# A change to a kernel

A Trainium2 kernel in raw Bass. Each change is traced through the code before it is run; then its result is given, and at the end why.

## The inputs

From the reference program:

~~~python
kernel_name = 'mk_vit_tower_d1_tok_img4096_r4_0917ee'
_drawn_inputs = setup_inputs
def setup_inputs(seed: int=0):
    np.random.seed(seed)
    _w = jnp.asarray
    def _rec_inputs():
        import jax
        import jax.numpy as jnp
        _rk = jax.random.key(seed)
        x = -0.0064186 + 0.999588 * jax.random.normal(jax.random.fold_in(_rk, 1), (64, 128, 64, 2), jnp.float32)
        return x
    x = _rec_inputs()
    def _L0_tok_setup():
        import jax, jax.numpy as jnp
        import numpy as np
        import math
        H, N, C, L_VAL = (128, 64, 1, 1024)
        EPS = 1e-07
        def _reciprocal(x, epsilon):
            xc = jnp.conj(x)
            return xc / (x * xc + epsilon)
        key = jax.random.key(seed)
        k1, k2, k3 = jax.random.split(key, 3)
        log_dt = math.log(0.001) + jax.random.uniform(k1, (H,), dtype=jnp.float32) * (math.log(0.1) - math.log(0.001))
        log_dt = jnp.tile(log_dt[:, None], (1, 2))
        lam_im = jax.random.normal(k2, (N,), dtype=jnp.float32)
        Lambda = jnp.stack([-0.5 * jnp.ones((N,), jnp.float32), lam_im], axis=-1)
        W = jax.random.normal(k3, (C, H, N, 2), dtype=jnp.float32)
        return {'log_dt': log_dt, 'Lambda': Lambda, 'W': W, 'L': L_VAL}
    _L0_tok_all = _L0_tok_setup()
    _L0_tok_in = {k: v for k, v in _L0_tok_all.items() if k in ('log_dt', 'Lambda')}
    del _L0_tok_all
    def _L0_attn_setup():
        import jax, jax.numpy as jnp
        import numpy as np
        import math
        FACTOR = 1
        key = jax.random.key(seed)
        x = jax.random.normal(key, (8, 128, 1024), dtype=jnp.float32)
        return {'x': x}
    _L0_attn_all = _L0_attn_setup()
    _L0_attn_in = {k: v for k, v in _L0_attn_all.items() if k in ()}
    del _L0_attn_all
    def _L0_ffn_setup():
        import jax, jax.numpy as jnp
        import numpy as np
        import math
        B, S, IN, OUT = (4, 512, 1024, 1024)
        E, R, K = (8, 64, 128)
        SCALE = 64.0 / 64.0
        MULTIPLIER = 1.0
        key = jax.random.key(seed)
        ks = jax.random.split(key, 6)
        return {'x': jax.random.normal(ks[0], (B, S, IN), jnp.float32), 'W_org': jax.random.normal(ks[1], (OUT, IN), jnp.float32) * 0.02, 'lora_down': jax.random.normal(ks[2], (E, IN, R), jnp.float32) * 0.02, 'lora_up': jax.random.normal(ks[3], (E, R, OUT), jnp.float32) * 0.02, 'lora_keys': jax.random.normal(ks[4], (E, K), jnp.float32), 'Wq': jax.random.normal(ks[5], (K, IN), jnp.float32) * 0.02}
    _L0_ffn_all = _L0_ffn_setup()
    _L0_ffn_in = {k: v for k, v in _L0_ffn_all.items() if k in ('W_org', 'lora_down', 'lora_up', 'lora_keys', 'Wq')}
    del _L0_ffn_all
    return {'x': x, 'L0_tok_log_dt': _L0_tok_in['log_dt'], 'L0_tok_Lambda': _L0_tok_in['Lambda'], 'L0_ffn_W_org': _L0_ffn_in['W_org'], 'L0_ffn_lora_down': _L0_ffn_in['lora_down'], 'L0_ffn_lora_up': _L0_ffn_in['lora_up'], 'L0_ffn_lora_keys': _L0_ffn_in['lora_keys'], 'L0_ffn_Wq': _L0_ffn_in['Wq']}
def setup_inputs(seed=0):
    import zlib
    import numpy as np
    out = dict(_drawn_inputs(seed))
    spreads = {}
    factors = {'L0_ffn_lora_keys': 8.0, 'L0_ffn_Wq': 8.0}
    for name, (base, spread) in spreads.items():
        noise = np.random.default_rng([zlib.crc32(name.encode()), seed]).standard_normal(out[name].shape)
        drawn = base * np.exp(spread * noise) if base else spread * noise
        out[name] = jnp.asarray(drawn.astype(out[name].dtype))
    for name, factor in factors.items():
        out[name] = (out[name] * factor).astype(out[name].dtype)
    return out
~~~

## The kernel

This version passes the check below. Parts that the changes do not touch are left out, as marked.

~~~python
from contextlib import ExitStack
import numpy as np
import concourse.bass as bass
from concourse import mybir
F32 = mybir.dt.float32
F16 = mybir.dt.float16
U32 = mybir.dt.uint32
I32 = mybir.dt.int32
ALU = mybir.AluOpType
ACT = mybir.ActivationFunctionType
AX = mybir.AxisListType.X
P = 128
# ... lines 13 to 15 left out
L = 1024
HALF = L // 2
PARTS = 4
PART = L // PARTS
E, R, KEY = 8, 64, 128
ER = E * R
IC = L // P
RC = ER // P
WH = IC // 2
Q = 256
M = 257
MS = 258
ROW = 2 * L
LN_EPS = 1e-5
REC_EPS = 1e-7
TOP = 2.0 ** 13
# ... lines 32 to 37 stand in the diff
GROW, SIGN, LOWER, UPPER, NLOWER, PHASE, SHIFT = range(7)
def split16(a):
    hi = a.astype(np.float16)
    return hi, (a - hi.astype(np.float64)).astype(np.float16)
def dft_constants():
# ... lines 43 to 50 left out
    fwd = np.concatenate([re_even, re_odd, im_even, im_odd]).reshape(8, P, Q).transpose(1, 0, 2)
    m = np.arange(M)[None]
    weight = np.where(even.T == HALF, 1.0, 2.0)
    inv = np.concatenate([weight * np.cos(w * (even.T * m % L)), 2 * np.cos(w * (odd.T * m % L))])
    inv = np.pad(inv, ((0, 0), (0, MS - M))).reshape(4, P, MS).transpose(1, 0, 2)
    return np.stack(split16(fwd), 1), np.stack(split16(inv), 1)
def vit_tower(nc, wre, wim, log_dt, lam, w_org, down, up, keys, wq, fwd_c, inv_c, eye, out):
    with ExitStack() as ctx:
        def sb(name, shape, dt=F32):
            return ctx.enter_context(nc.sbuf_tensor(name, shape, dt))
        k_rows = nc.dram_tensor("k_rows", (NT * H, L), F32, kind="Internal").ap()
        by_half = k_rows.rearrange("(c h) (a b) -> a c h b", c=NT, a=2)
        out_rows = out.rearrange("c h l -> (c h) l")
# ... lines 64 to 73 stand in the diff
        s2 = sb("s2", [P, PARTS, H])
        pos = sb("pos", [P, PART])
        side = sb("side", [P, SHIFT + PARTS])
        half = sb("half", [P, WH, L])
        half_loaded = ctx.enter_context(nc.semaphore("half_loaded"))
        tables(nc, locals())
# ... lines 80 to 86 stand in the diff
    down, up, keys, wq, log_dt, lam = (v[k] for k in ("down", "up", "keys", "wq", "log_dt", "lam"))
    with ExitStack() as ctx:
        def sb(name, shape, dt=F32):
            return ctx.enter_context(nc.sbuf_tensor(name, shape, dt))
        def sem(name):
            return ctx.enter_context(nc.semaphore(name))
        wf = sb("wf", [P, IC, L])
        df = sb("df", [P, IC, ER])
# ... lines 95 to 109 stand in the diff
        zneg = sb("zneg", [P, 2, H])
# ... lines 111 to 118 left out
        wk = [sb(f"wk{i}", [P, 2, H]) for i in range(6)]
# ... lines 120 to 138 stand in the diff
        funcs_ready = sem("funcs_ready")
        pos_ready = sem("pos_ready")
        block = ctx.enter_context(nc.Block())
        @block.sync
        def _(sp):
# ... lines 144 to 148 left out
            sp.dma_start(wf[:, :, :], w_chunks).then_inc(w_loaded, 16)
            sp.dma_start(df[:, :, :], down.rearrange("(c p) o -> p c o", p=P)).then_inc(down_loaded, 16)
            sp.dma_start(uf[:, :, :], up.rearrange("(c p) o -> p c o", p=P)).then_inc(up_loaded, 16)
            sp.dma_start(ident[:, :], v["eye"]).then_inc(const_loaded, 16)
            sp.dma_start(fwd[:, :, :, :], v["fwd_c"]).then_inc(const_loaded, 16)
            sp.dma_start(inv[:, :, :, :], v["inv_c"]).then_inc(const_loaded, 16)
            sp.dma_start(half[:, :, :], w_chunks[:, 0:WH]).then_inc(half_loaded, 16)
            sp.wait_ge(const_loaded, 48)
        @block.tensor
        def _(pe):
            pe.wait_ge(wq_loaded, 32)
            for c in range(IC):
                last = nc.tensor.matmul(ps_kq[:, c * E:(c + 1) * E], wqf[:, c * P:(c + 1) * P], keysf[:, :],
# ... lines 162 to 168 stand in the diff
            nc.gpsimd.iota(pos[:, :], [[1, PART]], base=0, channel_multiplier=0,
                           allow_small_or_imprecise_dtypes=True).then_inc(pos_ready, 1)
            nc.gpsimd.memset(ones[:, :], 1.0).then_inc(fills_ready, 1)
            nc.gpsimd.memset(one_half[:, :], 0.5).then_inc(fills_ready, 1)
            pool.wait_ge(fills_ready, 2)
            pool.wait_ge(total_copied, 1)
            nc.gpsimd.tensor_tensor(root[:, :], total[:, :], one_half[:, :], ALU.pow).then_inc(root_ready, 1)
        @block.scalar
        def _(act):
            act.wait_ge(small_loaded, 48)
            nc.scalar.activation(dt[:, :, :], dt[:, :, :], ACT.Exp).then_inc(dt_ready, 1)
            act.wait_ge(args_ready, 1)
            nc.scalar.activation(th[:, :, :], tin[:, :, :], ACT.Tanh).then_inc(funcs_ready, 1)
# ... lines 182 to 198 stand in the diff
            def ts(out, in0, a, b=None, op0=ALU.mult, op1=ALU.bypass):
                return V.tensor_scalar(out, in0, a, b, op0, op1)
# ... lines 201 to 279 left out
            for a in range(PARTS):
# ... lines 281 to 292 left out
                V.scalar_tensor_tensor(s2[:, a], q[1][:, :], side[:, NLOWER:NLOWER + 1], q[3][:, :], ALU.mult, ALU.subtract)
                dve.drain()
            dve.wait_ge(total_ready, 1)
            ts(total[:, :], ps_sums[:, :], 2.0 ** -80, None, ALU.max).then_inc(total_copied, 1)
# ... lines 297 to 318 stand in the diff
    w16, scale, half, half_loaded = v["w16"], v["scale"], v["half"], v["half_loaded"]
    w_chunks = v["w_org"].rearrange("(c p) o -> p c o", p=P)
    HG = HB // 2
    with ExitStack() as ctx:
        def sb(name, shape, dt=F32):
            return ctx.enter_context(nc.sbuf_tensor(name, shape, dt))
        def sem(name):
            return ctx.enter_context(nc.semaphore(name))
# ... lines 327 to 337 left out
        ps = ctx.enter_context(nc.psum_tensor("ps_k", [P, HB, HALF], F32))
# ... lines 339 to 358 left out
        def has(r, u, off):
            return not isinstance(r, int) or 2 * r + u + off >= 0
        def upto(eng, sm, r, u, off, per=1, short=0):
            if isinstance(r, int):
                if 2 * r + u + off >= 0:
                    eng.wait_ge(sm, per * (2 * r + u + off + 1) - short)
            else:
                eng.wait_ge(sm, r * (2 * per) + per * (u + off + 1) - short)
# ... lines 367 to 418 left out
        def _(act):
# ... lines 420 to 425 left out
            def body(r, u):
                upto(act, par_ready, r, u, 0)
                upto(act, wave_ready, r, u, -2)
                for j in range(HB):
                    last = nc.scalar.activation(amp[:, u, j], pos[:, :], ACT.Exp, scale=zrb[:, u, j:j + 1])
# ... lines 431 to 481 left out
        def _(pe):
            def body(r, u):
                upto(pe, wp_ready, r, u, 0)
                upto(pe, wave_ready, r, u, 0)
                for j in range(HB):
                    if j % HG == 0:
                        upto(pe, copied, r, u, -1, HB, HB - HG - j)
                    for q in range(2):
                        last = nc.tensor.matmul(ps[:, j, q * PART:(q + 1) * PART],
                                                wp[:, u, j, q].rearrange("p a c -> p (a c)"), wav[:, u, j],
                                                start=True, stop=True)
                    if j % HG == HG - 1:
# ... lines 494 to 500 stand in the diff
    copies = [t.rearrange("(h w n) o -> w h (n o)", h=H, w=2) for t in twice]
    with ExitStack() as ctx:
        def sb(name, shape, dt=F32):
            return ctx.enter_context(nc.sbuf_tensor(name, shape, dt))
        def sem(name):
            return ctx.enter_context(nc.semaphore(name))
        u16 = sb("u16", [P, 2, RC, L], F16)
# ... lines 508 to 512 left out
        foT = sb("foT", [P, 2, 8, P], F16)
        sq = sb("sq", [P, 2, HALF])
        pw = sb("pw", [P, HALF])
        pT = sb("pT", [P, 2, 4, P], F16)
        osb = sb("osb", [P, M])
        cb = sb("cb", [P, HALF + 1])
        gb = sb("gb", [P, GATHERS, L])
        x2 = sb("x2", [P, 2, L])
        x2n = sb("x2n", [P, L])
        xT = sb("xT", [P, 2, 2, IC, P], F16)
# ... lines 523 to 528 stand in the diff
        st = sb("st", [P, 12])
        mv = sb("mv", [P, 2])
        st2 = sb("st2", [P, 12])
        mv2 = sb("mv2", [P, 2])
        c1 = sb("c1", [P, 2, 2])
        n1 = sb("n1", [P, 2, 2])
        nk = sb("nk", [P, 2])
        c2 = sb("c2", [P, 2])
        n2 = sb("n2", [P, 2])
        mhalf = sb("mhalf", [P, 1])
        m8 = sb("m8", [P, 8])
        i8 = sb("i8", [P, 8], U32)
        lag = sb("lag", [P, GATHERS], U32)
        mir = sb("mir", [P, 3])
        own = sb("own", [P, 2])
        notown = sb("notown", [P, 2])
        keep = sb("keep", [P, 4])
        idx = sb("idx", [P, GATHERS], U32)
        rowbase = sb("rowbase", [P, 1], U32)
        val = sb("val", [P, 6])
        nv0 = sb("nv0", [P, 1])
        e6 = sb("e6", [P, 6])
        wsum = sb("wsum", [P, 1])
        rsum = sb("rsum", [P, 2])
        wf = sb("wfac", [P, 2, 8])
        tr = ctx.enter_context(nc.psum_tensor("tr", [P, 2, 512], F32))
# ... lines 555 to 561 stand in the diff
        out_stored = [sem(f"out_stored{u}") for u in range(2)]
        down_loaded = sem("down_loaded")
        w_hi, w_lo, down_hi, down_lo, up_hi, up_lo = (
            sem(n) for n in ("w_hi", "w_lo", "down_hi", "down_lo", "up_hi", "up_lo"))
        const_ready = sem("const_ready")
# ... lines 567 to 573 stand in the diff
        down_st = gb[:, 0:RC, :].rearrange("p a b -> p (a b)").rearrange("p (c o) -> p c o", c=IC)
        block = ctx.enter_context(nc.Block())
        FIRST, LOOP = -3, (1, 30)
        def steps(eng, step, first=FIRST):
# ... lines 578 to 584 left out
        def at(r, u, i):
            return isinstance(r, int) and 2 * r + u == i
        def has(r, u, off):
            return not isinstance(r, int) or 0 <= 2 * r + u + off < NT
        def upto(eng, name, r, u, off, per=1):
            sm = S[name]
            if isinstance(r, int):
                if 2 * r + u + off >= 0:
                    eng.wait_ge(sm, per * (2 * r + u + off + 1))
            else:
                eng.wait_ge(sm, r * (2 * per) + per * (u + off + 1))
# ... lines 596 to 603 left out
        def _(sp):
            def number(r, mult, add):
                return mult * r + add if isinstance(r, int) else sp.snap(r * mult + add)
            def step(r, u):
# ... lines 608 to 622 left out
                if has(r, u, 1):
                    if has(r, u, -1):
                        sp.wait_ge(out_stored[tm], st_need)
                    sp.dma_start(x2[:, t1], k_rows[bass.ds(row1, H), :]).then_inc(base_loaded[t1], 16)
                if has(r, u, 3):
                    for copy in range(2):
                        if has(r, u, 1):
                            sp.wait_ge(S["x2_ready"], gone_need)
# ... lines 631 to 637 left out
            sp.dma_start(half[:, :, :], up.rearrange("(c p) o -> p c o", p=P)).then_inc(half_loaded, 16)
# ... lines 639 to 643 left out
        def _(pool):
            G = nc.gpsimd
            G.memset(mean_of[:, :], 1.0 / H).then_inc(const_ready, 1)
            G.memset(mhalf[:, :], -0.5).then_inc(const_ready, 1)
# ... lines 648 to 659 stand in the diff
                    dma_upto(pool, doubled, r, u, 1, 32)
                    upto(pool, "x2_ready", r, u, 0)
                    upto(pool, "vals_ready", r, u, 1)
                    G.tensor_tensor(idx[:, :], lag[:, :], rowbase[:, :].broadcast_to([P, GATHERS]), ALU.add)
                    pool.drain()
# ... lines 665 to 670 stand in the diff
                        .then_inc(S["fold_odd1"], 1)
                    upto(pool, "fold_odd1", r, u, 3)
                    upto(pool, "t1_done", r, u, 1)
                    lo, hi = odd[:, 1:Q + 1], odd[:, HALF - 1:Q - 1:-1]
                    G.tensor_tensor(fo[:, a, 2], lo, hi, ALU.subtract).then_inc(S["fold_odd"], 1)
                    G.tensor_tensor(fo[:, a, 3], lo, hi, ALU.add).then_inc(S["fold_odd"], 1)
                if has(r, u, 2):
                    upto(pool, "t2_done", r, u, 1)
                    upto(pool, "sq_done", r, u, 2)
                    G.tensor_tensor(pw[:, :], sq[:, 0], sq[:, 1], ALU.add).then_inc(S["p_ready"], 1)
                if has(r, u, 1):
                    upto(pool, "stats2", r, u, 1)
                    G.tensor_tensor(n2[:, 0:1], c2[:, 0:1], mhalf[:, :], ALU.pow).then_inc(S["rstd2"], 1)
                    upto(pool, "rstd2", r, u, 1)
                    G.tensor_tensor(n2[:, 1:2], c2[:, 1:2], n2[:, 0:1], ALU.mult).then_inc(S["norm2"], 1)
            steps(pool, step)
        @block.scalar
        def _(act):
            A = nc.scalar.activation
            act.wait_ge(half_loaded, 32)
# ... lines 691 to 696 stand in the diff
                    upto(act, "fold_even", r, u, 2)
                    upto(act, "fold_odd1", r, u, 2)
                    A(xn[:, :], kt[:, a], ACT.Identity, scale=n1[:, a, 0:1], bias=n1[:, a, 1:2]).then_inc(S["xn_ready"], 1)
# ... lines 700 to 711 stand in the diff
                    A(foT[:, 0].rearrange("p c h -> p (c h)"), tr[:, :, :].rearrange("p a b -> p (a b)"), ACT.Copy)\
# ... lines 713 to 719 stand in the diff
                    upto(act, "wf_ready", r, u, 1)
                    dma_upto(act, base_loaded, r, u, 1)
                    A(x2[:, t], x2[:, t], ACT.Identity, scale=wf[:, t, 6:7], bias=wf[:, t, 7:8])\
                        .then_inc(S["acc0_done"], 1)
                if has(r, u, 2):
                    upto(act, "p_ready", r, u, 1)
                    upto(act, "f_done", r, u, 2)
                    A(sq[:, :, :], fe[:, :, :], ACT.Square, scale=1.0 / 32).then_inc(S["sq_done"], 1)
                if has(r, u, 0):
                    upto(act, "acc_done", r, u, -1)
                    upto(act, "h_tr", r, u, 0)
                    A(hT[:, 0].rearrange("p c h -> p (c h)"), tr[:, 1], ACT.Copy).then_inc(S["hT_hi"], 1)
                if has(r, u, 2):
                    upto(act, "i_done", r, u, 1)
                    upto(act, "t2_done", r, u, 2)
                    A(pT[:, 0].rearrange("p c h -> p (c h)"), tr[:, 0], ACT.Copy).then_inc(S["pT_hi"], 1)
                if at(r, u, -2):
                    act.wait_ge(half_loaded, 48)
                    A(u16[:, 0], half[:, :, :], ACT.Copy, scale=scale[:, 2:3]).then_inc(up_hi, 1)
                if has(r, u, 1):
# ... lines 740 to 742 left out
                    A(x2n[:, :], x2[:, t], ACT.Identity, scale=n2[:, 0:1], bias=n2[:, 1:2]).then_inc(S["x2n_ready"], 1)
                if has(r, u, 2):
                    upto(act, "corr_done", r, u, 1)
                    upto(act, "i_done", r, u, 2)
                    A(osb[:, :], fe[:, 1, 0:M], ACT.Copy).then_inc(S["o_copied"], 1)
                if has(r, u, 1):
# ... lines 749 to 751 left out
                    A(xT[:, t, 0].rearrange("p c h -> p (c h)"), tr[:, :, :].rearrange("p a b -> p (a b)"), ACT.Copy)\
                        .then_inc(S["xT_hi"], 1)
            steps(act, step)
        @block.vector
        def _(dve):
            V = nc.vector
# ... lines 758 to 763 stand in the diff
                    stt(w16[:, 1, WH + c], half[:, c], scale[:, 0:1], w16[:, 0, WH + c], ALU.mult, ALU.subtract)\
                        .then_inc(w_lo, 1)
            dve.wait_ge(const_ready, 3)
            def stats(src, st_, mv_, c_, name):
                V.bn_stats(st_[:, 0:6], src[:, 0:512])
                V.bn_stats(st_[:, 6:12], src[:, 512:1024])
                dve.drain()
                V.bn_aggr(mv_[:, :], st_[:, :])
                dve.drain()
# ... lines 773 to 783 stand in the diff
                    dve.drain()
                if has(r, u, 3):
                    a = (u + 3) % 2
                    dma_upto(dve, k_loaded, r, u, 3)
                    stats(kt[:, a], st, mv, c1[:, a], "stats1")
# ... lines 789 to 825 stand in the diff
                    dve.drain()
                    V.tensor_tensor(rsum[:, 1:2], rsum[:, 0:1], nk[:, 0:1], ALU.mult)
                    dve.drain()
                    ts(wf[:, t, 0:6], e6[:, :], rsum[:, 1:2])
                    ts(wf[:, t, 6:7], e6[:, 5:6], rsum[:, 1:2], 1.0, ALU.mult, ALU.add)
# ... lines 831 to 843 stand in the diff
                    V.tensor_tensor(evn[:, 1:HALF], xn[:, 1:HALF], xn[:, L - 1:HALF:-1], ALU.add)
                    V.tensor_copy(evn[:, 0:HALF + 1:HALF], xn[:, 0:HALF + 1:HALF])
# ... lines 846 to 849 left out
                    V.tensor_tensor(fo[:, a, 1], lo, hi, ALU.subtract)
                    dve.drain().then_inc(S["even_folded"], 1)
                if at(r, u, -3):
                    w_low(range(WH // 2, WH))
# ... lines 854 to 888 stand in the diff
                    V.tensor_tensor(xT[:, t, 1].rearrange("p c h -> p (c h)"), tr[:, :, :].rearrange("p a b -> p (a b)"),
                                    xT[:, t, 0].rearrange("p c h -> p (c h)"), ALU.subtract).then_inc(S["xT_lo"], 1)
            steps(dve, step)
        @block.tensor
# ... lines 893 to 904 stand in the diff
                    for a, b in PASSES:
                        for o in range(2):
                            m = mm(acc[:, o], x[:, a, c], w16[:, b, c, o * 512:(o + 1) * 512],
# ... lines 908 to 936 left out
            def step(r, u):
                x = xT[:, u]
                if at(r, u, 0):
                    pe.wait_ge(down_lo, 1)
                    pe.wait_ge(w_lo, WH)
# ... lines 942 to 957 stand in the diff
                    upto(pe, "foT_lo", r, u, 2)
                    upto(pe, "corr_done", r, u, 1)
                    forward().then_inc(S["f_done"], 1)
                if has(r, u, 0):
# ... lines 962 to 965 left out
                    transposes(tr[:, 1], hs[:, :], RC).then_inc(S["h_tr"], 1)
                if has(r, u, 2):
                    upto(pe, "p_ready", r, u, 2)
                    transposes(tr[:, 0], pw[:, :], 4).then_inc(S["t2_done"], 1)
                if has(r, u, 0):
                    base(x, range(5, IC)).then_inc(S["base_done"], 1)
# ... lines 972 to 975 left out
                if has(r, u, 0):
                    upto(pe, "hT_lo", r, u, 0)
                    if at(r, u, 0):
                        pe.wait_ge(up_lo, 1)
# ... lines 980 to 1014 left out
~~~

## The check

Each version is built for the chip and then run in the instruction-level simulator with its race detector on. The run must end, and the outputs must be finite and agree with the reference within bounds. A version can fail by a data race, a semaphore race, a deadlock, NaN or inf, wrong values, a read of memory that it has not written, or a refusal by the build. The simulator fills memory that was never written with NaN and refuses most reads of bytes that still belong to an earlier tile.

## Change 1, to the kernel above

~~~diff
--- before.py
+++ after.py
@@ -32,6 +32,7 @@
 DOWN_TOP = 2.0 ** 9
 ROUND = 12582912.0
 TURN = 6.283185
+SCORE = KEY ** -0.5
 HB = 8
 NB = H // HB
 GATHERS = 5
@@ -64,10 +65,10 @@
         ident = sb("ident", [P, P])
         w16 = sb("w16", [P, 2, IC, L], F16)
         d16 = sb("d16", [P, 2, IC, ER], F16)
-        kq16 = sb("kq16", [P, 2, IC, E], F16)
+        kq = sb("kq", [P, IC, E])
         fwd = sb("fwd", [P, 2, 8, Q], F16)
         inv = sb("inv", [P, 2, 4, MS], F16)
-        scale = sb("scale", [P, 8])
+        scale = sb("scale", [P, 4])
         zr = sb("zr", [P, H])
         turns = sb("turns", [P, H])
         s1 = sb("s1", [P, PARTS, H])
@@ -80,7 +81,7 @@
         generate(nc, locals())
         tower(nc, locals())
 def tables(nc, v):
-    ident, kq16, fwd, inv, scale = (v[k] for k in ("ident", "kq16", "fwd", "inv", "scale"))
+    ident, kq, fwd, inv, scale = (v[k] for k in ("ident", "kq", "fwd", "inv", "scale"))
     half, half_loaded = v["half"], v["half_loaded"]
     zr, turns, s1, s2, pos, side = (v[k] for k in ("zr", "turns", "s1", "s2", "pos", "side"))
     w_chunks = v["w_org"].rearrange("(c p) o -> p c o", p=P)
@@ -95,15 +96,13 @@
         uf = sb("uf", [P, RC, L])
         wqf = sb("wqf", [P, L])
         keysf = sb("keysf", [P, E])
-        kqf = sb("kqf", [P, IC, E])
         ones = sb("ones", [P, P])
-        sums = sb("sums", [P, 4])
-        total = sb("total", [P, 4])
-        root = sb("root", [P, 4])
-        one_half = sb("one_half", [P, 4])
-        power = sb("power", [P, 4])
-        limit = sb("limit", [P, 5])
-        squares = sb("squares", [P, IC * E])
+        sums = sb("sums", [P, 3])
+        total = sb("total", [P, 3])
+        root = sb("root", [P, 3])
+        one_half = sb("one_half", [P, 3])
+        power = sb("power", [P, 3])
+        limit = sb("limit", [P, 4])
         lamf = sb("lamf", [P, 2])
         dt = sb("dt", [P, 2, H])
         z = sb("z", [P, 2, H])
@@ -120,19 +119,16 @@
         re, im = sb("re", [P, 2, H]), sb("im", [P, 2, H])
         q = [sb(f"q{i}", [P, H]) for i in range(10)]
         ps_kq = ctx.enter_context(nc.psum_tensor("ps_kq", [P, IC * E], F32))
-        ps_sums = ctx.enter_context(nc.psum_tensor("ps_sums", [P, 4], F32))
+        ps_sums = ctx.enter_context(nc.psum_tensor("ps_sums", [P, 3], F32))
         w_loaded, down_loaded, up_loaded = sem("w_loaded"), sem("down_loaded"), sem("up_loaded")
         const_loaded = sem("const_loaded")
         wq_loaded = sem("wq_loaded")
         kq_done = sem("kq_done")
-        kq_copied = sem("kq_copied")
         fills_ready = sem("fills_ready")
         sums_ready = sem("sums_ready")
         total_ready = sem("total_ready")
         total_copied = sem("total_copied")
         root_ready = sem("root_ready")
-        scale_ready = sem("scale_ready")
-        kq_hi = sem("kq_hi")
         small_loaded = sem("small_loaded")
         dt_ready = sem("dt_ready")
         args_ready = sem("args_ready")
@@ -162,7 +158,7 @@
                                         start=True, stop=True)
             last.then_inc(kq_done, 1)
             pe.wait_ge(fills_ready, 2)
-            pe.wait_ge(sums_ready, 4)
+            pe.wait_ge(sums_ready, 3)
             nc.tensor.matmul(ps_sums[:, :], ones[:, :], sums[:, :], start=True, stop=True).then_inc(total_ready, 1)
         @block.gpsimd
         def _(pool):
@@ -182,17 +178,11 @@
             nc.scalar.activation(ex[:, :, :], ein[:, :, :], ACT.Exp).then_inc(funcs_ready, 1)
             nc.scalar.activation(sn[:, :, :], ang[:, :, :], ACT.Sin, scale=TURN).then_inc(funcs_ready, 1)
             act.wait_ge(kq_done, 1)
-            nc.scalar.activation(kqf[:, :, :], ps_kq[:, :].rearrange("p (c e) -> p c e", e=E), ACT.Copy)\
-                .then_inc(kq_copied, 1)
-            act.wait_ge(kq_copied, 1)
-            nc.scalar.activation(squares[:, :], kqf[:, :, :].rearrange("p c e -> p (c e)"), ACT.Square,
-                                 accum_out=sums[:, 3:4]).then_inc(sums_ready, 1)
+            nc.scalar.activation(kq[:, :, :], ps_kq[:, :].rearrange("p (c e) -> p c e", e=E), ACT.Copy)
             for k, (t, arrived) in enumerate(((wf, w_loaded), (df, down_loaded), (uf, up_loaded))):
                 flat = t[:, :, :].rearrange("p a b -> p (a b)")
                 act.wait_ge(arrived, 16)
                 nc.scalar.activation(flat, flat, ACT.Square, accum_out=sums[:, k:k + 1]).then_inc(sums_ready, 1)
-            act.wait_ge(scale_ready, 1)
-            nc.scalar.activation(kq16[:, 0], kqf[:, :, :], ACT.Copy, scale=scale[:, 3:4]).then_inc(kq_hi, 1)
         @block.vector
         def _(dve):
             V = nc.vector
@@ -297,22 +287,17 @@
             dve.wait_ge(root_ready, 1)
             V.tensor_scalar(power[:, :].bitcast(I32), root[:, :].bitcast(I32), 0x7F800000, None, ALU.bitwise_and)
             dve.drain()
-            V.reciprocal(limit[:, 0:4], power[:, :])
+            V.reciprocal(limit[:, 0:3], power[:, :])
             dve.drain()
             ts(scale[:, 1:2], limit[:, 1:2], DOWN_TOP)
-            ts(scale[:, 3:4], limit[:, 3:4], TOP)
-            ts(limit[:, 4:5], limit[:, 0:1], TOP)
-            ts(scale[:, 5:6], power[:, 3:4], 1.0 / (TOP * np.sqrt(KEY)))
+            ts(limit[:, 3:4], limit[:, 0:1], TOP)
             dve.drain()
             V.scalar_tensor_tensor(scale[:, 2:3], limit[:, 2:3], TOP, scale[:, 1:2], ALU.mult, ALU.mult)
             dve.drain()
-            V.tensor_tensor(scale[:, 0:1], limit[:, 4:5], scale[:, 2:3], ALU.min)
+            V.tensor_tensor(scale[:, 0:1], limit[:, 3:4], scale[:, 2:3], ALU.min)
             dve.drain()
             V.scalar_tensor_tensor(scale[:, 2:3], scale[:, 0:1], 1.0 / DOWN_TOP, power[:, 1:2], ALU.mult, ALU.mult)
-            V.reciprocal(scale[:, 4:5], scale[:, 0:1])
-            dve.drain().then_inc(scale_ready, 1)
-            dve.wait_ge(kq_hi, 1)
-            V.scalar_tensor_tensor(kq16[:, 1], kqf[:, :, :], scale[:, 3:4], kq16[:, 0], ALU.mult, ALU.subtract)
+            V.reciprocal(scale[:, 3:4], scale[:, 0:1])
 def generate(nc, v):
     zr, turns, s1, s2, pos, side = (v[k] for k in ("zr", "turns", "s1", "s2", "pos", "side"))
     wre, wim, by_half = v["wre"], v["wim"], v["by_half"]
@@ -494,7 +479,7 @@
                         last.then_inc(k_done, 1)
             blocks(pe, body)
 def tower(nc, v):
-    ident, w16, d16, kq16, fwd, inv, scale = (v[k] for k in ("ident", "w16", "d16", "kq16", "fwd", "inv", "scale"))
+    ident, w16, d16, kq, fwd, inv, scale = (v[k] for k in ("ident", "w16", "d16", "kq", "fwd", "inv", "scale"))
     k_rows, out_rows, down, up = v["k_rows"], v["out_rows"], v["down"], v["up"]
     half, half_loaded = v["half"], v["half_loaded"]
     twice = [nc.dram_tensor(f"k_twice{u}", (H * ROW, 1), F32, kind="Internal").ap() for u in range(2)]
@@ -523,6 +508,8 @@
         hs = sb("hs", [P, ER])
         hT = sb("hT", [P, 2, RC, P], F16)
         mean_of = sb("mean_of", [P, P])
+        xsum = sb("xsum", [P, IC])
+        xkq = sb("xkq", [P, E, IC])
         sc = sb("sc", [P, E])
         ex8 = sb("ex8", [P, E])
         soft = sb("soft", [P, 4])
@@ -555,7 +542,7 @@
         fe = ctx.enter_context(nc.psum_tensor("fe", [P, 2, 512], F32))
         acc = ctx.enter_context(nc.psum_tensor("acc", [P, 2, 512], F32))
         hps = ctx.enter_context(nc.psum_tensor("hps", [P, 512], F32))
-        small = ctx.enter_context(nc.psum_tensor("small", [P, 512], F32))
+        mean = ctx.enter_context(nc.psum_tensor("mean", [P, E], F32))
         k_loaded = [sem(f"k_loaded{u}") for u in range(2)]
         base_loaded = [sem(f"base_loaded{u}") for u in range(2)]
         doubled = [sem(f"doubled{u}") for u in range(2)]
@@ -567,7 +554,7 @@
         base_ready = sem("base_ready")
         names = ("stats1 rstd1 norm1 xn_ready fold_even even_folded fold_odd1 fold_odd t1_done foT_hi foT_lo f_done sq_done "
                  "p_ready t2_done pT_hi pT_lo i_done o_copied corr_done vals_ready wexp_done "
-                 "wf_ready acc0_done x2_ready stats2 rstd2 norm2 x2n_ready t3_done xT_hi xT_lo ds_done s_copied "
+                 "wf_ready acc0_done x2_ready stats2 rstd2 norm2 x2n_ready t3_done xT_hi xT_lo xsum_ready down_done sc_ready "
                  "mean_done smax_done sexp_done hs_ready h_tr hT_hi hT_lo base_done acc_done out_ready").split()
         S = {n: sem(n) for n in names}
         gathered = [sem(f"gathered{s}") for s in range(GATHERS)]
@@ -648,12 +635,6 @@
             G.iota(rowbase[:, :], [[0, 1]], base=0, channel_multiplier=ROW).then_inc(const_ready, 1)
             pool.wait_ge(const_ready, 3)
             def step(r, u):
-                if has(r, u, 3):
-                    a = (u + 3) % 2
-                    upto(pool, "stats1", r, u, 3)
-                    G.tensor_tensor(n1[:, a, 0:1], c1[:, a, 0:1], mhalf[:, :], ALU.pow).then_inc(S["rstd1"], 1)
-                    upto(pool, "rstd1", r, u, 3)
-                    G.tensor_tensor(n1[:, a, 1:2], c1[:, a, 1:2], n1[:, a, 0:1], ALU.mult).then_inc(S["norm1"], 1)
                 if has(r, u, 1):
                     if at(r, u, -1):
                         pool.wait_ge(down_lo, 1)
@@ -665,6 +646,12 @@
                     for s in range(GATHERS):
                         G.indirect_dma_start(gb[:, s], None, twice[(u + 1) % 2],
                                              bass.IndirectOffsetOnAxis(ap=idx[:, s:s + 1], axis=0)).then_inc(gathered[s], 16)
+                if has(r, u, 3):
+                    a = (u + 3) % 2
+                    upto(pool, "stats1", r, u, 3)
+                    G.tensor_tensor(n1[:, a, 0:1], c1[:, a, 0:1], mhalf[:, :], ALU.pow).then_inc(S["rstd1"], 1)
+                    upto(pool, "rstd1", r, u, 3)
+                    G.tensor_tensor(n1[:, a, 1:2], c1[:, a, 1:2], n1[:, a, 0:1], ALU.mult).then_inc(S["norm1"], 1)
                 if has(r, u, 3):
                     upto(pool, "xn_ready", r, u, 3)
                     G.tensor_tensor(odd[:, 1:HALF], xn[:, 1:HALF], xn[:, L - 1:HALF:-1], ALU.subtract)\
@@ -691,6 +678,9 @@
             for c in range(WH):
                 A(w16[:, 0, WH + c], half[:, c], ACT.Copy, scale=scale[:, 0:1]).then_inc(w_hi, 1)
             def step(r, u):
+                if has(r, u, 1):
+                    upto(act, "vals_ready", r, u, 1)
+                    A(e6[:, :], val[:, :], ACT.Exp, bias=nv0[:, :], accum_out=wsum[:, :]).then_inc(S["wexp_done"], 1)
                 if has(r, u, 3):
                     a = (u + 3) % 2
                     upto(act, "norm1", r, u, 3)
@@ -700,12 +690,6 @@
                 if at(r, u, -3):
                     act.wait_ge(down_loaded, 16)
                     A(d16[:, 0], down_st, ACT.Copy, scale=scale[:, 1:2]).then_inc(down_hi, 1)
-                if has(r, u, 1):
-                    upto(act, "vals_ready", r, u, 1)
-                    A(e6[:, :], val[:, :], ACT.Exp, bias=nv0[:, :], accum_out=wsum[:, :]).then_inc(S["wexp_done"], 1)
-                if has(r, u, 0):
-                    upto(act, "ds_done", r, u, 0)
-                    A(sc[:, :], small[:, 0:E], ACT.Copy).then_inc(S["s_copied"], 1)
                 if has(r, u, 2):
                     upto(act, "f_done", r, u, 1)
                     upto(act, "t1_done", r, u, 2)
@@ -713,7 +697,7 @@
                         .then_inc(S["foT_hi"], 1)
                 if has(r, u, 0):
                     upto(act, "smax_done", r, u, 0)
-                    A(ex8[:, :], small[:, E:2 * E], ACT.Exp, scale=scale[:, 5:6], bias=soft[:, 1:2],
+                    A(ex8[:, :], mean[:, :], ACT.Exp, scale=SCORE, bias=soft[:, 1:2],
                       accum_out=soft[:, 2:3]).then_inc(S["sexp_done"], 1)
                 if has(r, u, 1):
                     t = (u + 1) % 2
@@ -758,6 +742,7 @@
             def ts(out, in0, a, b=None, op0=ALU.mult, op1=ALU.bypass):
                 return V.tensor_scalar(out, in0, a, b, op0, op1)
             stt = V.scalar_tensor_tensor
+            LOW_PARTS_AT = 4
             def w_low(chunks):
                 for c in chunks:
                     dve.wait_ge(w_hi, c + 1)
@@ -773,11 +758,28 @@
                 ts(c_[:, 0:1], mv_[:, 1:2], LN_EPS, None, ALU.add)
                 ts(c_[:, 1:2], mv_[:, 0:1], -1.0)
                 dve.drain().then_inc(S[name], 1)
+            def low_parts(r, u):
+                if has(r, u, 0):
+                    upto(dve, "hT_hi", r, u, 0)
+                    V.tensor_tensor(hT[:, 1].rearrange("p c h -> p (c h)"), tr[:, 1],
+                                    hT[:, 0].rearrange("p c h -> p (c h)"), ALU.subtract).then_inc(S["hT_lo"], 1)
+                if has(r, u, 2):
+                    upto(dve, "pT_hi", r, u, 2)
+                    V.tensor_tensor(pT[:, 1].rearrange("p c h -> p (c h)"), tr[:, 0],
+                                    pT[:, 0].rearrange("p c h -> p (c h)"), ALU.subtract).then_inc(S["pT_lo"], 1)
             def step(r, u):
+                if has(r, u, 0):
+                    V.tensor_reduce(xsum[:, :], tr[:, :, :].rearrange("p a (c h) -> p (a c) h", h=P), axis=AX, op=ALU.add)\
+                        .then_inc(S["xsum_ready"], 1)
+                    dve.drain()
+                    V.tensor_tensor(xkq[:, :, :], kq[:, :, :].rearrange("p c e -> p e c"),
+                                    xsum[:, :].unsqueeze(1).broadcast_to([P, E, IC]), ALU.mult)
+                    dve.drain()
+                    V.tensor_reduce(sc[:, :], xkq[:, :, :], axis=AX, op=ALU.add).then_inc(S["sc_ready"], 1)
                 if has(r, u, -1):
                     upto(dve, "acc_done", r, u, -1)
                     t = (u - 1) % 2
-                    stt(x2[:, t], acc[:, :, :].rearrange("p a b -> p (a b)"), scale[:, 4:5], x2[:, t],
+                    stt(x2[:, t], acc[:, :, :].rearrange("p a b -> p (a b)"), scale[:, 3:4], x2[:, t],
                         ALU.mult, ALU.add).then_inc(S["out_ready"], 1)
                 if has(r, u, 1):
                     V.tensor_copy(nk[:, :], n1[:, (u + 1) % 2])
@@ -789,37 +791,6 @@
                 if at(r, u, -3):
                     w_low(range(0, WH // 2))
                 if has(r, u, 1):
-                    dve.drain()
-                    V.max_index(i8[:, :], m8[:, :], cb[:, 1:HALF + 1])
-                    dve.drain()
-                    ts(lag[:, 0:3], i8[:, 0:3], 1.0, None, ALU.add)
-                    ts(mir[:, :], i8[:, 0:3], -1.0, float(L - 1), ALU.mult, ALU.add)
-                    ts(own[:, :], i8[:, 0:2], float(HALF - 1), None, ALU.is_equal)
-                    dve.drain()
-                    ts(notown[:, :], own[:, :], -1.0, 1.0, ALU.mult, ALU.add)
-                    dve.drain()
-                    V.tensor_tensor(keep[:, 0:2], notown[:, :], mir[:, 0:2], ALU.mult)
-                    V.tensor_tensor(keep[:, 2:4], notown[:, :], m8[:, 0:2], ALU.mult)
-                    V.tensor_copy(val[:, 0:3], m8[:, 0:3])
-                    V.tensor_copy(val[:, 5:6], cb[:, 0:1])
-                    ts(nv0[:, :], cb[:, 0:1], -1.0)
-                    dve.drain()
-                    stt(lag[:, 3:5], own[:, :], mir[:, 2:3], keep[:, 0:2], ALU.mult, ALU.add)
-                    stt(val[:, 3:5], own[:, :], m8[:, 2:3], keep[:, 2:4], ALU.mult, ALU.add)
-                    dve.drain().then_inc(S["vals_ready"], 1)
-                if at(r, u, 0):
-                    dve.wait_ge(up_hi, 1)
-                    stt(u16[:, 1], half[:, :, :], scale[:, 2:3], u16[:, 0], ALU.mult, ALU.subtract).then_inc(up_lo, 1)
-                if has(r, u, 2):
-                    upto(dve, "foT_hi", r, u, 2)
-                    V.tensor_tensor(foT[:, 1].rearrange("p c h -> p (c h)"), tr[:, :, :].rearrange("p a b -> p (a b)"),
-                                    foT[:, 0].rearrange("p c h -> p (c h)"), ALU.subtract).then_inc(S["foT_lo"], 1)
-                if has(r, u, 0):
-                    upto(dve, "mean_done", r, u, 0)
-                    V.tensor_reduce(soft[:, 0:1], small[:, E:2 * E], axis=AX, op=ALU.max)
-                    dve.drain()
-                    ts(soft[:, 1:2], soft[:, 0:1], scale[:, 5:6], -1.0, ALU.mult, ALU.mult).then_inc(S["smax_done"], 1)
-                if has(r, u, 1):
                     t = (u + 1) % 2
                     upto(dve, "wexp_done", r, u, 1)
                     V.reciprocal(rsum[:, 0:1], wsum[:, :])
@@ -831,13 +802,45 @@
                     V.tensor_copy(wf[:, t, 7:8], nk[:, 1:2])
                     dve.drain().then_inc(S["wf_ready"], 1)
                 if has(r, u, 0):
+                    upto(dve, "mean_done", r, u, 0)
+                    V.tensor_reduce(soft[:, 0:1], mean[:, :], axis=AX, op=ALU.max)
+                    dve.drain()
+                    ts(soft[:, 1:2], soft[:, 0:1], -SCORE).then_inc(S["smax_done"], 1)
+                if has(r, u, 2):
+                    upto(dve, "foT_hi", r, u, 2)
+                    V.tensor_tensor(foT[:, 1].rearrange("p c h -> p (c h)"), tr[:, :, :].rearrange("p a b -> p (a b)"),
+                                    foT[:, 0].rearrange("p c h -> p (c h)"), ALU.subtract).then_inc(S["foT_lo"], 1)
+                if has(r, u, 0):
                     upto(dve, "sexp_done", r, u, 0)
                     V.reciprocal(soft[:, 3:4], soft[:, 2:3])
                     dve.drain()
                     upto(dve, "h_tr", r, u, -1)
+                    upto(dve, "down_done", r, u, 0)
                     stt(hs[:, :].rearrange("p (e r) -> p e r", e=E), hps[:, :].rearrange("p (e r) -> p e r", e=E),
                         soft[:, 3:4], ex8[:, :].unsqueeze(2).broadcast_to([P, E, R]), ALU.mult, ALU.mult)\
                         .then_inc(S["hs_ready"], 1)
+                if has(r, u, 1):
+                    t = (u + 1) % 2
+                    upto(dve, "acc0_done", r, u, 1)
+                    for s in range(GATHERS):
+                        if s == LOW_PARTS_AT:
+                            low_parts(r, u)
+                        if isinstance(r, int):
+                            dve.wait_ge(gathered[s], 16 * (2 * r + u + 2))
+                        else:
+                            dve.wait_ge(gathered[s], r * 32 + 16 * (u + 2))
+                        last = stt(x2[:, t], gb[:, s], wf[:, t, s:s + 1], x2[:, t], ALU.mult, ALU.add)
+                        if s < GATHERS - 1:
+                            dve.drain()
+                    last.then_inc(S["x2_ready"], 1)
+                if not has(r, u, 1):
+                    low_parts(r, u)
+                if has(r, u, 1):
+                    dve.drain()
+                    stats(x2[:, (u + 1) % 2], st2, mv2, c2, "stats2")
+                if at(r, u, 0):
+                    dve.wait_ge(up_hi, 1)
+                    stt(u16[:, 1], half[:, :, :], scale[:, 2:3], u16[:, 0], ALU.mult, ALU.subtract).then_inc(up_lo, 1)
                 if has(r, u, 3):
                     a = (u + 3) % 2
                     upto(dve, "xn_ready", r, u, 3)
@@ -854,35 +857,30 @@
                 if at(r, u, -2):
                     dve.wait_ge(down_hi, 1)
                     stt(d16[:, 1], down_st, scale[:, 1:2], d16[:, 0], ALU.mult, ALU.subtract).then_inc(down_lo, 1)
-                if has(r, u, 1):
-                    t = (u + 1) % 2
-                    upto(dve, "acc0_done", r, u, 1)
-                    for s in range(GATHERS):
-                        if isinstance(r, int):
-                            dve.wait_ge(gathered[s], 16 * (2 * r + u + 2))
-                        else:
-                            dve.wait_ge(gathered[s], r * 32 + 16 * (u + 2))
-                        last = stt(x2[:, t], gb[:, s], wf[:, t, s:s + 1], x2[:, t], ALU.mult, ALU.add)
-                        if s < GATHERS - 1:
-                            dve.drain()
-                    last.then_inc(S["x2_ready"], 1)
-                if has(r, u, 0):
-                    upto(dve, "hT_hi", r, u, 0)
-                    V.tensor_tensor(hT[:, 1].rearrange("p c h -> p (c h)"), tr[:, 1],
-                                    hT[:, 0].rearrange("p c h -> p (c h)"), ALU.subtract).then_inc(S["hT_lo"], 1)
-                if has(r, u, 2):
-                    upto(dve, "pT_hi", r, u, 2)
-                    V.tensor_tensor(pT[:, 1].rearrange("p c h -> p (c h)"), tr[:, 0],
-                                    pT[:, 0].rearrange("p c h -> p (c h)"), ALU.subtract).then_inc(S["pT_lo"], 1)
-                if has(r, u, 1):
-                    dve.drain()
-                    stats(x2[:, (u + 1) % 2], st2, mv2, c2, "stats2")
                 if has(r, u, 2):
                     upto(dve, "o_copied", r, u, 2)
                     V.tensor_tensor(cb[:, 0:M], fe[:, 0, 0:M], osb[:, :], ALU.add)
                     V.tensor_tensor(cb[:, HALF:Q:-1], fe[:, 0, 0:Q], osb[:, 0:Q], ALU.subtract)
                     dve.drain().then_inc(S["corr_done"], 1)
                     V.max(m8[:, :], cb[:, 1:HALF + 1])
+                    dve.drain()
+                    V.max_index(i8[:, :], m8[:, :], cb[:, 1:HALF + 1])
+                    dve.drain()
+                    ts(lag[:, 0:3], i8[:, 0:3], 1.0, None, ALU.add)
+                    ts(mir[:, :], i8[:, 0:3], -1.0, float(L - 1), ALU.mult, ALU.add)
+                    ts(own[:, :], i8[:, 0:2], float(HALF - 1), None, ALU.is_equal)
+                    dve.drain()
+                    ts(notown[:, :], own[:, :], -1.0, 1.0, ALU.mult, ALU.add)
+                    dve.drain()
+                    V.tensor_tensor(keep[:, 0:2], notown[:, :], mir[:, 0:2], ALU.mult)
+                    V.tensor_tensor(keep[:, 2:4], notown[:, :], m8[:, 0:2], ALU.mult)
+                    V.tensor_copy(val[:, 0:3], m8[:, 0:3])
+                    V.tensor_copy(val[:, 5:6], cb[:, 0:1])
+                    ts(nv0[:, :], cb[:, 0:1], -1.0)
+                    dve.drain()
+                    stt(lag[:, 3:5], own[:, :], mir[:, 2:3], keep[:, 0:2], ALU.mult, ALU.add)
+                    stt(val[:, 3:5], own[:, :], m8[:, 2:3], keep[:, 2:4], ALU.mult, ALU.add)
+                    dve.drain().then_inc(S["vals_ready"], 1)
                 if has(r, u, 1):
                     t = (u + 1) % 2
                     upto(dve, "xT_hi", r, u, 1)
@@ -893,12 +891,11 @@
         def _(pe):
             mm = nc.tensor.matmul
             PASSES = ((0, 0), (0, 1), (1, 0))
-            def down_and_scores(x):
+            def down_product(x):
                 for c in range(IC):
                     for a, b in PASSES:
                         first, last = c == 0 and (a, b) == (0, 0), c == IC - 1 and a == 1
-                        mm(hps[:, :], x[:, a, c], d16[:, b, c], start=first, stop=last)
-                        m = mm(small[:, 0:E], x[:, a, c], kq16[:, b, c], start=first, stop=last)
+                        m = mm(hps[:, :], x[:, a, c], d16[:, b, c], start=first, stop=last)
                 return m
             def base(x, chunks):
                 for c in chunks:
@@ -942,16 +939,16 @@
                 if has(r, u, 0):
                     upto(pe, "xT_lo", r, u, 0)
                     upto(pe, "hs_ready", r, u, -1)
-                    down_and_scores(x).then_inc(S["ds_done"], 1)
+                    down_product(x).then_inc(S["down_done"], 1)
                 if has(r, u, 2):
                     a = (u + 2) % 2
                     upto(pe, "fold_odd", r, u, 2, 2)
                     upto(pe, "even_folded", r, u, 2)
-                    upto(pe, "xT_lo", r, u, 0)
+                    upto(pe, "xsum_ready", r, u, 0)
                     transposes(tr_flat, fo[:, a].rearrange("p a b -> p (a b)"), 8).then_inc(S["t1_done"], 1)
                 if has(r, u, 0):
-                    upto(pe, "s_copied", r, u, 0)
-                    mm(small[:, E:2 * E], mean_of[:, :], sc[:, :], start=True, stop=True).then_inc(S["mean_done"], 1)
+                    upto(pe, "sc_ready", r, u, 0)
+                    mm(mean[:, :], mean_of[:, :], sc[:, :], start=True, stop=True).then_inc(S["mean_done"], 1)
                     upto(pe, "out_ready", r, u, -1)
                     base(x, range(0, 3))
                 if has(r, u, 2):
~~~

### Trace

1. The hunks in order.
- `SCORE` is added. `kq` [P,IC,E] fp32 replaces `kq16`, and `scale` shrinks to 4 columns.
- Tables: `kqf`, `squares`, `kq_copied`, `scale_ready` and `kq_hi` go. `sums`, `total`, `root`, `power` and `ps_sums` become 3 wide, `limit` 4 wide, and PE waits `sums_ready` 3.
- Tower: `xsum` and `xkq` are added, `mean` [P,E] replaces `small`, and semaphores `xsum_ready`, `down_done`, `sc_ready` replace `ds_done`, `s_copied`.
- Pool: the gathers move ahead of `norm1`.
- ACT: the weight Exp moves to the step's start, the `small` copy goes, and the score Exp reads `mean`.
- DVE: scores from `tr` come first; the lag search moves behind `corr_done`; `low_parts` runs inside the gather loop; `up_lo` and the folds come later.
- PE: the score matmuls go, and t1 waits `xsum_ready`.

2. Tables arithmetic. `reciprocal(limit[:, 0:3], power)` is 3 against 3. `limit[:, 3:4]` takes limit 0 times TOP, a drain follows, and the `min` reads column 3. `scale[:, 3:4]` is the reciprocal of `scale[:, 0:1]`, drained before, and the tower's output `stt` now reads column 3. ACT uses columns 0, 1 and 2, written as before. No printed line reads column 4 or higher.

3. Do three squares still cover `sums`? k runs 0..2, one increment each, so 3 is reached with every column written. Might PE write `ps_sums` while ACT still reads `ps_kq`? The copy to `kq` precedes the squares on ACT, and the Trainium skill states that ScalarE's queue is strict FIFO. The third square's increment therefore lies behind the copy.

4. Who orders ACT's `kq` write, which has no increment, before the DVE read at tower step 0? The write is in the first Block and the read in the third, past two Block ends. The old last DVE write of `kq16[:, 1]` also carried no increment. The boundary carries `w16`, `scale` and `inv` alike, so this closes unless Block ends do not join engines, which nothing printed suggests.

5. Score algebra. `tr` is [P,2,512]; `p a (c h) -> p (a c) h` has strides 128 and 1, giving 8 chunks of 128 tokens. `xsum[l,c]` sums over tokens. `xkq[p,e,c]` is kq[p,c,e] times xsum[p,c]: shapes [128,8,8] on both inputs, with the broadcast on the middle axis. The reduction over c leaves `sc` [128,8]. `mean_of` holds 1/H everywhere, so the matmul sums partitions and gives the mean of x·kq. Earlier, token rows were averaged after the dot product; the two sums commute. The old scale undid TOP/power and divided by sqrt(KEY); `SCORE` is that 128^-0.5 alone. The bias is minus SCORE times the maximum. The values agree.

6. Is `tr` still x2n transposed when `xsum` reads it? At step i, DVE has just finished `xT_lo` of step i-1, behind `xT_hi`, hence behind t3 and ACT's read. PE's next printed `tr` write is t1, which waits `upto(pe, "xsum_ready", r, u, 0)`, count i+1. At i = -2, -1 no wait is emitted and no xsum exists. At i = 62, 63 there is no t1, but `h_tr` follows `hs_ready`, which is later on DVE than xsum. ACT's next `tr` read follows t1 or h_tr. No bank conflict arises there.

7. Reuse of `sc` and `mean`. DVE rewrites `sc` at i+1 after waiting `mean_done` of i. PE rewrites `mean` after `sc_ready` of i+1, which DVE reaches only past `sexp_done` of i, so both readers are done. DVE's maximum read drains before `smax_done`, so ACT's Exp does not meet it. Banks: tr 2, fe 2, acc 2, hps 1 and mean 1 make 8, with `mean` starting after seven full banks.

8. `hps`: the old chain implied the down matmuls were finished through the scores. Now `upto(dve, "down_done", r, u, 0)` stands before the `hs` instruction, and PE's next down product waits `hs_ready`.

9. The lag search at step i now serves block i+2. `vals_ready` becomes i+3 at step i; ACT and Pool at step i+1 wait for off 1, count i+3. At i = -2 the first value serves step -1, count 1. Can DVE overwrite `lag`, `val` or `nv0` too soon? At step i DVE has passed `wexp_done` for i+1 (val, nv0 read) and all five `gathered` for i+1, which follow Pool's drained `idx`. `e6` and `wsum`: ACT rewrites them after `vals_ready`, behind DVE's read in program order with drains. At `max_index`, `m8` is drained first. Closed.

10. `nk` is copied from n1[(i+1)%2], the slot Pool fills for i+3. Pool waits `stats1` of i+3, which DVE increments after the copy and several drains. The drain after the copy is printed, and more follow before `rsum` reads `nk`.

11. `low_parts`: with has(1) it runs before s = 4; otherwise once after, at i = -3, -2, 63 and 64. At 63 only the hT half runs, at -1 and -2 only the pT half, so every count occurs once. The s = 3 accumulate is drained, s = 4 then reads x2, and `last` is s = 4. hT_lo reads bank tr[:,1] while ACT may read tr[:,0]: different banks.

12. Deadlock, middle step i. DVE: xsum, out, stats1, rsum (ACT's first instruction), `mean_done` (PE after t1; t1 needs only step i-1 folds and xsum), foT_lo, hs. ACT: Exp, xn (Pool norm1 behind gathers, whose waits are x2_ready i, vals i+1 and doubled i+1, all from earlier steps), foT_hi, score Exp, acc0 (wf_ready, earlier on DVE), sq. PE: f after foT_lo, h_tr after hs, t2 after `p_ready`; Pool's sum needs sq and xn. Then hT_hi and pT_hi release DVE, stats2 feeds x2n, osb follows, then corr. No edge points back.

13. First steps. Pool at -1 waits `down_lo`, which DVE gives in step -2, needing `norm1` of step -2, issued earlier by Pool. At step 0 PE waits `up_lo`; DVE gives it after low_parts and stats2, which need h_tr and t2, both earlier on PE. No cycle.

14. Weighing: no fault follows from the printed lines. The riskiest new access is DVE's reduction over `tr`, closed on the writing side by the `xsum_ready` wait before t1 and on the reading side by the earlier `xT_hi` wait. A residue lies in the unprinted PE and SP lines. The forecast is a pass.

Verdict before the run: it passes the check (chance of passing: 86 in 100).

### Result

The version passed the check.

## Why change 1 passed

A near version failed with a data race:

~~~text
RaceCondition: Single-core race (core 0)
READ(xsum) without proper synchronization with prior op WRITE(xsum) which is DVE instruction #3714, but this READ is only synchronized with DVE instructions through #3712.
Prior Instruction I-2566 : DVE TensorReduce out=[dt.float32@xsum_set:[[8, 128], [1, 8]]] in=[dt.float32@tr_set:[[1024, 128], [128, 8], [1, 128]]] op=AluOpType.add axis=AxisListType.X  update:S[xsum_ready]++1
Current Instruction I-2569 : DVE TensorTensor out=[dt.float32@xkq_set:[[64, 128], [1, 64]]] in=[dt.float32@kq_set:[[64, 128], [1, 8], [8, 8]], dt.float32@xsum_set:[[8, 128], [0, 8], [1, 8]]] op=AluOpType.mult 
~~~

From that version to this one (the hunks that bear on the fault; 9 others are left out):

~~~diff
--- before.py
+++ after.py
@@ -769,4 +769,12 @@
                                     pT[:, 0].rearrange("p c h -> p (c h)"), ALU.subtract).then_inc(S["pT_lo"], 1)
             def step(r, u):
+                if has(r, u, 0):
+                    V.tensor_reduce(xsum[:, :], tr[:, :, :].rearrange("p a (c h) -> p (a c) h", h=P), axis=AX, op=ALU.add)\
+                        .then_inc(S["xsum_ready"], 1)
+                    dve.drain()
+                    V.tensor_tensor(xkq[:, :, :], kq[:, :, :].rearrange("p c e -> p e c"),
+                                    xsum[:, :].unsqueeze(1).broadcast_to([P, E, IC]), ALU.mult)
+                    dve.drain()
+                    V.tensor_reduce(sc[:, :], xkq[:, :, :], axis=AX, op=ALU.add).then_inc(S["sc_ready"], 1)
                 if has(r, u, -1):
                     upto(dve, "acc_done", r, u, -1)
@@ -784,40 +792,4 @@
                     w_low(range(0, WH // 2))
                 if has(r, u, 1):
-                    dve.drain()
-                    V.max_index(i8[:, :], m8[:, :], cb[:, 1:HALF + 1])
-                    dve.drain()
-                    ts(lag[:, 0:3], i8[:, 0:3], 1.0, None, ALU.add)
-                    ts(mir[:, :], i8[:, 0:3], -1.0, float(L - 1), ALU.mult, ALU.add)
-                    ts(own[:, :], i8[:, 0:2], float(HALF - 1), None, ALU.is_equal)
-                    dve.drain()
-                    ts(notown[:, :], own[:, :], -1.0, 1.0, ALU.mult, ALU.add)
-                    dve.drain()
-                    V.tensor_tensor(keep[:, 0:2], notown[:, :], mir[:, 0:2], ALU.mult)
-                    V.tensor_tensor(keep[:, 2:4], notown[:, :], m8[:, 0:2], ALU.mult)
-                    V.tensor_copy(val[:, 0:3], m8[:, 0:3])
-                    V.tensor_copy(val[:, 5:6], cb[:, 0:1])
-                    ts(nv0[:, :], cb[:, 0:1], -1.0)
-                    dve.drain()
-                    stt(lag[:, 3:5], own[:, :], mir[:, 2:3], keep[:, 0:2], ALU.mult, ALU.add)
-                    stt(val[:, 3:5], own[:, :], m8[:, 2:3], keep[:, 2:4], ALU.mult, ALU.add)
-                    dve.drain().then_inc(S["vals_ready"], 1)
-                if at(r, u, 0):
-                    dve.wait_ge(up_hi, 1)
-                    stt(u16[:, 1], half[:, :, :], scale[:, 2:3], u16[:, 0], ALU.mult, ALU.subtract).then_inc(up_lo, 1)
-                if has(r, u, 0):
-                    V.tensor_tensor(xkq[:, :, :], kq[:, :, :].rearrange("p c e -> p e c"),
-                                    xsum[:, :].unsqueeze(1).broadcast_to([P, E, IC]), ALU.mult)
-                    dve.drain()
-                    V.tensor_reduce(sc[:, :], xkq[:, :, :], axis=AX, op=ALU.add).then_inc(S["sc_ready"], 1)
-                if has(r, u, 2):
-                    upto(dve, "foT_hi", r, u, 2)
-                    V.tensor_tensor(foT[:, 1].rearrange("p c h -> p (c h)"), tr[:, :, :].rearrange("p a b -> p (a b)"),
-                                    foT[:, 0].rearrange("p c h -> p (c h)"), ALU.subtract).then_inc(S["foT_lo"], 1)
-                if has(r, u, 0):
-                    upto(dve, "mean_done", r, u, 0)
-                    V.tensor_reduce(soft[:, 0:1], mean[:, :], axis=AX, op=ALU.max)
-                    dve.drain()
-                    ts(soft[:, 1:2], soft[:, 0:1], -SCORE).then_inc(S["smax_done"], 1)
-                if has(r, u, 1):
                     t = (u + 1) % 2
                     upto(dve, "wexp_done", r, u, 1)
@@ -885,6 +887,4 @@
                     V.tensor_tensor(xT[:, t, 1].rearrange("p c h -> p (c h)"), tr[:, :, :].rearrange("p a b -> p (a b)"),
                                     xT[:, t, 0].rearrange("p c h -> p (c h)"), ALU.subtract).then_inc(S["xT_lo"], 1)
-                    V.tensor_reduce(xsum[:, :], tr[:, :, :].rearrange("p a (c h) -> p (a c) h", h=P), axis=AX, op=ALU.add)\
-                        .then_inc(S["xsum_ready"], 1)
             steps(dve, step)
         @block.tensor
~~~

The easiest place to break is the hand-off of `xsum` inside DVE. The new `V.tensor_reduce(xsum[:, :], ...)` writes it, and the `V.tensor_tensor(xkq[:, :, :], ...)` right behind reads it on the same engine. A `dve.drain()` now stands between them on every trip, and a second stands before the reduction into `sc`.

The near version shows what the first drain prevents. There the reduce was the last instruction of a step and the multiply came in the next one. While `has(r, u, 1)` held, drains in between covered the pair. In the last trip with `has(r, u, 0)`, step 63, that condition and `has(r, u, 3)` are false. Only the `acc_done` wait and the output `stt` then stand between them, which likely matches I-2566 to I-2569. The message says the read is synchronized only through #3712, while the write is #3714.

The rule comes from the message: DVE program order alone does not make the write visible. The VectorE page of the Trainium skill also says so, but its measurement found one intervening DVE op enough, so it does not show stale data for this spacing. The chip is not run.

On the other side, `upto(pe, "xsum_ready", r, u, 0)` keeps t1 from overwriting `tr` early.

The trace in hindsight. The forecast rested mainly on steps 6, 9 and 12: the ordering of `tr`, the counts of `vals_ready` (i+3 after step i) and the absence of a cycle. Recounting agrees, including `low_parts` outside the gather loop at -3, -2, 63 and 64 only.

There is a gap: step 5 checks the shapes and algebra of `xsum` and `xkq` but does not name the drain between them, the very line whose lack failed the near version. Step 14 ranks the read of `tr` as riskiest instead.

Step 4 rests on Block ends joining engines; the pass supports that for `kq`. The residue of unprinted PE and SP lines in step 14 is settled for the checker only.

To carry over. When a same-engine DVE write and its read are placed or moved across a software-pipelined step, look for a drain between them on the trips where conditional blocks drop out, above all the last one.
